# Expert-block phase: token-row prefetch moved to the scalar queue at distance three, block count read before the loops, overflow loop made conditional

A Trainium2 kernel in raw Bass, reviewed for correctness before it was run.

## The reference

~~~python
import numpy as np
import jax
import jax.numpy as jnp
def _softmax(x, axis=-1):
    return jax.nn.softmax(x, axis=axis)
def _gelu(x):
    return jax.nn.gelu(x, approximate=True)
def _silu(x):
    return jax.nn.silu(x)
def _sigmoid(x):
    return jax.nn.sigmoid(x)
def _layernorm(x, axis=-1, eps=1e-05):
    m = jnp.mean(x, axis=axis, keepdims=True)
    v = jnp.var(x, axis=axis, keepdims=True)
    return (x - m) / jnp.sqrt(v + eps)
def _scatter_add(tgt, idx, src, axis=0):
    return tgt.at[idx].add(src)
def _segment_sum(src, seg, n):
    return jax.ops.segment_sum(src, seg, n)
kernel_name = 'mk_early_fusion_d1_tok_img768_r4_aaea8b'
def setup_inputs(seed: int=0):
    np.random.seed(seed)
    _w = jnp.asarray
    def _rec_inputs():
        import jax
        import jax.numpy as jnp
        _rk = jax.random.key(seed)
        x = -0.00016672 + 0.999947 * jax.random.normal(jax.random.fold_in(_rk, 1), (8, 3, 96, 96), jnp.float32)
        txt = 7.79078e-05 + 0.554693 * jax.random.normal(jax.random.fold_in(_rk, 2), (8, 128, 192), jnp.float32)
        return (x, txt)
    x, txt = _rec_inputs()
    def _L0_tok_setup():
        import jax, jax.numpy as jnp
        import numpy as np
        PATCH = 16
        key = jax.random.key(seed)
        k1, k2, k3, k4 = jax.random.split(key, 4)
        B, C, H, W = (64, 3, 96, 96)
        embed_dim = 192
        num_patches = H // PATCH * (W // PATCH)
        patch_flat = PATCH * PATCH * 3
        x = jax.random.normal(k1, (B, C, H, W), dtype=jnp.float32)
        proj_w = jax.random.normal(k2, (embed_dim, patch_flat), dtype=jnp.float32) * 0.02
        proj_b = jax.random.normal(k3, (embed_dim,), dtype=jnp.float32) * 0.02
        pos_embed = jax.random.normal(k4, (1, num_patches, embed_dim), dtype=jnp.float32) * 0.02
        return {'x': x, 'proj_w': proj_w, 'proj_b': proj_b, 'pos_embed': pos_embed}
    _L0_tok_all = _L0_tok_setup()
    _L0_tok_in = {k: v for k, v in _L0_tok_all.items() if k in ('proj_w', 'proj_b', 'pos_embed')}
    del _L0_tok_all
    def _L0_attn_setup():
        import jax, jax.numpy as jnp
        import numpy as np
        import math
        B, S, E = (2, 512, 192)
        H = 12
        V = 50257
        EPS = 1e-05
        def _layernorm(x, w):
            mu = jnp.mean(x, axis=-1, keepdims=True)
            var = jnp.mean(jnp.square(x - mu), axis=-1, keepdims=True)
            return (x - mu) * jax.lax.rsqrt(var + EPS) * w
        key = jax.random.key(seed)
        ks = jax.random.split(key, 7)
        x = jax.random.normal(ks[0], (B, S, E), dtype=jnp.float32)
        e = jax.random.normal(ks[1], (B, S, E), dtype=jnp.float32)
        p = jax.random.normal(ks[2], (B, S, E), dtype=jnp.float32)
        ln_w = jnp.ones((E,), dtype=jnp.float32)
        W_qk = 0.02 * jax.random.normal(ks[3], (H, E), dtype=jnp.float32)
        W_o = 0.02 / math.sqrt(2 * 12) * jax.random.normal(ks[4], (E, H * E), dtype=jnp.float32)
        wte = 0.02 * jax.random.normal(ks[5], (V, E), dtype=jnp.float32)
        return {'x': x, 'e': e, 'p': p, 'ln_w': ln_w, 'W_qk': W_qk, 'W_o': W_o, 'wte': wte}
    _L0_attn_all = _L0_attn_setup()
    _L0_attn_in = {k: v for k, v in _L0_attn_all.items() if k in ('e', 'p', 'ln_w', 'W_qk', 'W_o', 'wte')}
    del _L0_attn_all
    def _L0_ffn_setup():
        import jax, jax.numpy as jnp
        import numpy as np
        B, S, D, F, E = (8, 512, 192, 768, 16)
        CAP = 64
        EPS = 1e-06
        def _switch_moe_block(x, ln_w, w_router, wi, wo):
            var = jnp.mean(jnp.square(x.astype(jnp.float32)), axis=-1, keepdims=True)
            normed = (x * jax.lax.rsqrt(var + EPS)).astype(x.dtype) * ln_w
            logits = jnp.einsum('bsd,de->bse', normed.astype(jnp.float32), w_router.astype(jnp.float32))
            probs = jax.nn.softmax(logits, axis=-1)
            expert_idx = jnp.argmax(probs, axis=-1)
            onehot = jax.nn.one_hot(expert_idx, E, dtype=jnp.float32)
            priority = jnp.cumsum(onehot, axis=1)
            keep = onehot * (priority <= CAP)
            pos = (priority - 1.0).astype(jnp.int32)
            dispatch = keep[..., None] * jax.nn.one_hot(pos, CAP, dtype=jnp.float32)
            expert_in = jnp.einsum('bsec,bsd->becd', dispatch, normed)
            h = jax.nn.relu(jnp.einsum('becd,edf->becf', expert_in, wi))
            expert_out = jnp.einsum('becf,efd->becd', h, wo)
            combined = jnp.einsum('bsec,becd->bsd', dispatch, expert_out)
            routed = jnp.sum(dispatch, axis=(2, 3)) > 0
            next_states = jnp.where(routed[..., None], combined.astype(x.dtype), normed)
            router_prob = jnp.max(probs, axis=-1, keepdims=True).astype(x.dtype)
            return x + router_prob * next_states
        key = jax.random.key(seed)
        k_x, k_r, k_wi, k_wo = jax.random.split(key, 4)
        x = jax.random.normal(k_x, (B, S, D), dtype=jnp.float32)
        ln_w = jnp.ones((D,), dtype=jnp.float32)
        w_router = jax.random.normal(k_r, (D, E), dtype=jnp.float32) * 0.02
        wi = jax.random.normal(k_wi, (E, D, F), dtype=jnp.float32) * D ** (-0.5)
        wo = jax.random.normal(k_wo, (E, F, D), dtype=jnp.float32) * F ** (-0.5)
        return {'x': x, 'ln_w': ln_w, 'w_router': w_router, 'wi': wi, 'wo': wo}
    _L0_ffn_all = _L0_ffn_setup()
    _L0_ffn_in = {k: v for k, v in _L0_ffn_all.items() if k in ('ln_w', 'w_router', 'wi', 'wo')}
    del _L0_ffn_all
    return {'x': x, 'txt': txt, 'L0_tok_proj_w': _L0_tok_in['proj_w'], 'L0_tok_proj_b': _L0_tok_in['proj_b'], 'L0_tok_pos_embed': _L0_tok_in['pos_embed'], 'L0_attn_e': _L0_attn_in['e'], 'L0_attn_p': _L0_attn_in['p'], 'L0_attn_ln_w': _L0_attn_in['ln_w'], 'L0_attn_W_qk': _L0_attn_in['W_qk'], 'L0_attn_W_o': _L0_attn_in['W_o'], 'L0_attn_wte': _L0_attn_in['wte'], 'L0_ffn_ln_w': _L0_ffn_in['ln_w'], 'L0_ffn_w_router': _L0_ffn_in['w_router'], 'L0_ffn_wi': _L0_ffn_in['wi'], 'L0_ffn_wo': _L0_ffn_in['wo']}
def reference(x, txt, L0_tok_proj_w, L0_tok_proj_b, L0_tok_pos_embed, L0_attn_e, L0_attn_p, L0_attn_ln_w, L0_attn_W_qk, L0_attn_W_o, L0_attn_wte, L0_ffn_ln_w, L0_ffn_w_router, L0_ffn_wi, L0_ffn_wo):
    import jax
    import jax.numpy as jnp
    def _L0_tok_ref(x, proj_w, proj_b, pos_embed):
        import jax, jax.numpy as jnp
        import numpy as np
        PATCH = 16
        p = PATCH
        B, C, H, W = x.shape
        x = x.reshape(B, C, H // p, p, W // p, p).transpose(0, 1, 2, 4, 3, 5)
        x = x.reshape(B, C, -1, p * p)
        x = jnp.swapaxes(x, 2, 3)
        x = x.reshape(B, -1, p * p * 3)
        x = jnp.einsum('bnd,ed->bne', x, proj_w) + proj_b
        return x + pos_embed
    def _L0_attn_ref(x, e, p, ln_w, W_qk, W_o, wte):
        import jax, jax.numpy as jnp
        import numpy as np
        import math
        B, S, E = (2, 512, 192)
        H = 12
        V = 50257
        EPS = 1e-05
        def _layernorm(x, w):
            mu = jnp.mean(x, axis=-1, keepdims=True)
            var = jnp.mean(jnp.square(x - mu), axis=-1, keepdims=True)
            return (x - mu) * jax.lax.rsqrt(var + EPS) * w
        xb, sb, eb = x.shape
        xn = _layernorm(x, ln_w)
        avg_wte = jnp.mean(wte, axis=0)
        Q = xn[:, None, :, :] * W_qk[None, :, None, :]
        attn = jnp.einsum('bhse,bhte->bhst', Q, Q) / math.sqrt(eb)
        causal = jnp.tril(jnp.ones((sb, sb), dtype=bool))
        attn = jnp.where(causal[None, None], attn, -jnp.inf)
        attn = jax.nn.softmax(attn, axis=-1)
        Vv = xn[:, None, :, :] - avg_wte[None, None, None, :]
        out = jnp.einsum('bhst,bhte->bhse', attn, Vv)
        N_reg = 1.0 / jnp.arange(1, sb + 1, dtype=jnp.float32)
        out = out * N_reg[None, None, :, None]
        out = out.transpose(0, 2, 1, 3).reshape(xb, sb, H * eb)
        out = out @ W_o.T
        return out
    def _L0_ffn_ref(x, ln_w, w_router, wi, wo):
        import jax, jax.numpy as jnp
        import numpy as np
        B, S, D, F, E = (8, 512, 192, 768, 16)
        CAP = 64
        EPS = 1e-06
        def _switch_moe_block(x, ln_w, w_router, wi, wo):
            var = jnp.mean(jnp.square(x.astype(jnp.float32)), axis=-1, keepdims=True)
            normed = (x * jax.lax.rsqrt(var + EPS)).astype(x.dtype) * ln_w
            logits = jnp.einsum('bsd,de->bse', normed.astype(jnp.float32), w_router.astype(jnp.float32))
            probs = jax.nn.softmax(logits, axis=-1)
            expert_idx = jnp.argmax(probs, axis=-1)
            onehot = jax.nn.one_hot(expert_idx, E, dtype=jnp.float32)
            priority = jnp.cumsum(onehot, axis=1)
            keep = onehot * (priority <= CAP)
            pos = (priority - 1.0).astype(jnp.int32)
            dispatch = keep[..., None] * jax.nn.one_hot(pos, CAP, dtype=jnp.float32)
            expert_in = jnp.einsum('bsec,bsd->becd', dispatch, normed)
            h = jax.nn.relu(jnp.einsum('becd,edf->becf', expert_in, wi))
            expert_out = jnp.einsum('becf,efd->becd', h, wo)
            combined = jnp.einsum('bsec,becd->bsd', dispatch, expert_out)
            routed = jnp.sum(dispatch, axis=(2, 3)) > 0
            next_states = jnp.where(routed[..., None], combined.astype(x.dtype), normed)
            router_prob = jnp.max(probs, axis=-1, keepdims=True).astype(x.dtype)
            return x + router_prob * next_states
        return _switch_moe_block(x, ln_w, w_router, wi, wo)
    h = _L0_tok_ref(x, L0_tok_proj_w, L0_tok_proj_b, L0_tok_pos_embed)
    h = jnp.concatenate([h, txt], axis=1)
    h = h + _L0_attn_ref(_layernorm(h, axis=-1), L0_attn_e, L0_attn_p, L0_attn_ln_w, L0_attn_W_qk, L0_attn_W_o, L0_attn_wte)
    h = h + _L0_ffn_ref(_layernorm(h, axis=-1), L0_ffn_ln_w, L0_ffn_w_router, L0_ffn_wi, L0_ffn_wo)
    return h
_drawn_inputs = setup_inputs
def setup_inputs(seed=0):
    import zlib
    import numpy as np
    out = dict(_drawn_inputs(seed))
    spreads = {'L0_attn_ln_w': (1.0, 0.6), 'L0_ffn_ln_w': (1.0, 0.593)}
    factors = {'L0_tok_proj_b': 3.221,
     'L0_tok_pos_embed': 3.212,
     'L0_attn_W_qk': 64.0,
     'L0_attn_wte': 64.0}
    for name, (base, spread) in spreads.items():
        noise = np.random.default_rng([zlib.crc32(name.encode()), seed]).standard_normal(out[name].shape)
        drawn = base * np.exp(spread * noise) if base else spread * noise
        out[name] = jnp.asarray(drawn.astype(out[name].dtype))
    for name, factor in factors.items():
        out[name] = (out[name] * factor).astype(out[name].dtype)
    return out
~~~

## The kernel before

This version passed the check below.

Parts that the change does not touch are left out, as marked.

~~~python
import numpy as np
import concourse.bass as bass
from concourse import mybir
from contextlib import ExitStack
NBATCH, SEQ, EMB, HEADS = 8, 164, 192, 12
IMG = 36
SA = 128
SB = SEQ - SA
EC = 96
E0, E1 = 128, EMB - 128
HB = 3
NG = HEADS // HB
WCH = HEADS + HEADS // 2
NBT = 3
BP = NBATCH * SB // NBT
SLOTS = NBATCH + NBT
EXP, FF, CAP, T = 16, 768, 64, 112
FC = FF // 128
TOK = NBATCH * SEQ
MAXB = EXP + (TOK - EXP) // T
NSLOT = 4
VOCAB = 50257
WR = 14
WCHUNKS = VOCAB // 128 // WR
WTAIL = VOCAB - 128 * WR * WCHUNKS
WBUF = 2
XBUF = NSLOT
XROWS = (MAXB + 1) * T
ZB = 4
DIV = -(-(1 << 20) // T)
assert (TOK + T) * DIV < 1 << 24 and (TOK + T) * (DIV * T - (1 << 20)) < 1 << 20 and (MAXB + 1) % ZB == 0
D_X, D_BASE, D_RP, D_ROW, DW = 0, EMB, 2 * EMB, 2 * EMB + 1, 2 * EMB + 2
BIG = 1 << 20
C_ID, C_MA, C_MB, C_NA, C_NB, C_NBP = 0, 128, 256, 256 + SEQ, 257 + SEQ, 258 + SEQ
NCST = C_NBP + NBT
C_EM, C_ROW, C_BI = 0, EXP, EXP + SLOTS
C_MAT = C_BI + 1
PAIRS = [(i, b) for i in range(NBT) for b in range(NBATCH) if b * SB < (i + 1) * BP and (b + 1) * SB > i * BP]
M_TRI, M_BB, M_BX, M_BA = 0, 1, 4, 6
NMAT = M_BA + len(PAIRS)
NCST2 = C_MAT + NMAT * 128
NEG = -1e30
GROUPS = [(0, NBATCH - 1, 128), (NBATCH - 1, NBATCH, 128), (NBATCH, SLOTS - 1, BP), (SLOTS - 1, SLOTS, BP)]
def program(nc, patches, projw, projb, pos, txtA, txtB, txtBp, wqk, lnw, lnc, wte, wo_attn,
            flnw, wrt, wi, wo, cst_d, cst2_d, out):
    f32, f32r, bf16, i32 = mybir.dt.float32, mybir.dt.float32r, mybir.dt.bfloat16, mybir.dt.int32
    ALU, ACT = mybir.AluOpType, mybir.ActivationFunctionType
    X = mybir.AxisListType.X
    ds = bass.ds
    xd = nc.dram_tensor("dispatched", (XROWS + 3 * T, DW), f32).ap()
    ctx = ExitStack()
    with ctx:
        def sb(name, shape, dt=f32):
            return ctx.enter_context(nc.sbuf_tensor(name, shape, dt))
        def pb(name):
            return ctx.enter_context(nc.psum_tensor(name, [128, 512], f32))
        def sem(name):
            return ctx.enter_context(nc.semaphore(name))
# ... lines 59 to 64 left out
        H = sb("H", [128, SLOTS, EMB])
# ... lines 66 to 74 left out
        VW = E0 + 3 * E1
# ... lines 76 to 80 left out
        PA, PB = sb("PA", [128, HEADS, SA]), sb("PB", [HB * SB, NG, SEQ])
        PTA = [sb(f"PTA{x}", [128, HEADS, SA], f32r) for x in "HL"]
# ... lines 83 to 88 left out
        WIN, WON = 2 * FC * 128, FC * EMB
# ... lines 90 to 106 left out
        drow = H[:, :, :]
        xb = [Awf[0:T, q * DW:(q + 1) * DW] for q in range(XBUF)]
        ysb = [paf[0:T, p * EMB:(p + 1) * EMB] for p in range(2)]
        yrow = [sb(f"yrow{p}", [T, 1], i32) for p in range(2)]
        xT = paf[0:EC, 2 * EMB:2 * EMB + 2 * T].rearrange("p (k n) -> p k n", k=2)
        hT = Awf[:, XBUF * DW:XBUF * DW + FC * T].rearrange("p (c n) -> p c n", c=FC)
        fst = sb("fst", [128, SLOTS, 6])
        fmv = sb("fmv", [128, SLOTS, 2])
# ... lines 115 to 126 left out
        bex, beC = sb("bex", [128, 2 * EXP]), sb("beC", [128, 1])
        beI = sb("beI", [1, MAXB + 4], i32)
        nbI = sb("nbI", [1, 2], i32)
        posI, dropI = sb("posI", [128, SLOTS], i32), sb("dropI", [128, SLOTS], i32)
        avg = sb("avg", [128, 2])
# ... lines 132 to 139 left out
        bE = pb("bE")
        bJ = pb("bJ")
        cst_in, cst2_in, mat_in, pat_in, txt_in, small_in, late_in, wo_in = (sem(n) for n in
            ("cst_in", "cst2_in", "mat_in", "pat_in", "txt_in", "small_in", "late_in", "wo_in"))
# ... lines 144 to 158 left out
        norm_ready, nT_sum, nT_ready, lg_ready, le_ready, lx_ready = (sem(n) for n in
            ("norm_ready", "nT_sum", "nT_ready", "lg_ready", "le_ready", "lx_ready"))
        oh_ready, rank_ready, kp_ready, grank_ready, pos_ready, tab_ready = (sem(n) for n in
            ("oh_ready", "rank_ready", "kp_ready", "grank_ready", "pos_ready", "tab_ready"))
        jb_used, hc_ready = sem("jb_used"), sem("hc_ready")
        be_ready, be_row = sem("be_ready"), sem("be_row")
        ohz_ready, zero_ready, zero_done, scattered = sem("ohz_ready"), sem("zero_ready"), sem("zero_done"), sem("scattered")
        wi_in, wox_in = ([sem(f"{n}{p}") for p in range(NSLOT)] for n in ("wi_in", "wox_in"))
        x_in = [sem(f"x_in{q}") for q in range(XBUF)]
        xT_sum, xT_ready = sem("xT_sum"), sem("xT_ready")
        h0_sum, h1_sum, h0_ready, h1_ready, y_sum, y_ready = (sem(n) for n in
            ("h0_sum", "h1_sum", "h0_ready", "h1_ready", "y_sum", "y_ready"))
        y_out = [sem(f"y_out{p}") for p in range(2)]
        drop_ready, drop_out, pool_seq, ones_ready = (sem(n) for n in ("drop_ready", "drop_out", "pool_seq", "ones_ready"))
        even_stored, odd_stored = sem("even_stored"), sem("odd_stored")
        def is0(b):
            return isinstance(b, int) and b == 0
        def for_blocks(eng, step):
            for q in range(XBUF):
                step(0, q)
            with eng.Fori(1, EXP // XBUF) as i:
                for q in range(XBUF):
                    step(i, q)
            eng.wait_ge(tab_ready, 1)
            nb = eng.value_load(nbI[0:1, 0:1], min_val=EXP, max_val=MAXB)
            with eng.Fori(EXP // XBUF, (MAXB + XBUF - 1) // XBUF) as i:
                for q in range(XBUF):
                    with eng.If(i * XBUF + q < nb):
                        step(i, q)
            return nb
        JBANK = (bJ, bJ, bO[0])
        def pt_round(q, x, bank):
            if q < 3:
                return PTA[x][:, 4 * q:4 * q + 4, :], bank[:, 0:4 * SA].rearrange("p (h s) -> p h s", h=4)
            if q == 3:
                return PTB0[x][:, :, :], bank[:, 0:HEADS * SB].rearrange("p (h s) -> p h s", h=HEADS)
            return PTB1[x][0:SB, :, :], bank[0:SB, 0:HEADS * SB].rearrange("p (h s) -> p h s", h=HEADS)
        def o_round(b, g):
            if g < 3:
                return oTA[:, 4 * g:4 * g + 4, :], bO[g % 2][:, 0:4 * SA].rearrange("p (h s) -> p h s", h=4)
            return oTB[:, 0:HEADS, ds(b * SB, SB)], bO[1][:, 0:HEADS * SB].rearrange("p (h s) -> p h s", h=HEADS)
        def e_round(b, g):
            if g < 3:
                return oTA[:, HEADS + 2 * g:HEADS + 2 * g + 2, :], bE[:, 0:2 * SA].rearrange("p (h s) -> p h s", h=2)
            return oTB[:, HEADS:WCH, ds(b * SB, SB)], bE[:, 0:6 * SB].rearrange("p (h s) -> p h s", h=6)
        wv = wte[0:128 * WR * WCHUNKS, :].rearrange("(p c r) e -> p c (r e)", p=128, c=WCHUNKS)
        block = ctx.enter_context(nc.Block())
        SPR = 5
        TPB = 6
        LAST = NBATCH - 1
        BANK = (1, 0, 0, 1, 0)
        def t_before(b, q):
            if q == "z":
                return TPB * b + 3
            return TPB * b + 1 + q + (q >= 2 and not (isinstance(b, int) and b == LAST))
        @block.sync
        def _(sp):
# ... lines 216 to 221 left out
            sp.dma_start(wo_sb[:, :, :], wo_attn).then_inc(wo_in, 16)
            for s in range(WBUF):
                sp.dma_start(wchunk[s], wv[:, s, :]).then_inc(wte_first, 16)
            sp.dma_start(H[0:BP, NBATCH:SLOTS, :], txtBp).then_inc(late_in, 16)
            sp.dma_start(cst2[:], cst2_d[:, 0:C_MAT]).then_inc(cst2_in, 16)
            sp.dma_start(wtail[:], wte[VOCAB - WTAIL:VOCAB, :]).then_inc(wtail_in, 16)
            sp.wait_ge(zero_ready, 1)
            for n in range(XROWS // (ZB * T)):
                sp.dma_start(xd[n * ZB * T:(n + 1) * ZB * T, :].rearrange("(p n) e -> p n e", n=ZB),
                             zeros[0:T, :].unsqueeze(1).to_broadcast([T, ZB, DW])).then_inc(zero_done, 16)
            sp.dma_start(mat32, cst2_d[:, C_MAT:NCST2]).then_inc(mat_in, 16)
            sp.wait_ge(acc_ready, 1)
            def weights(e, q):
                sp.dma_start(wi_sb[q], wi[ds(e, 1)].rearrange("x p k c m -> (x p) k c m")).then_inc(wi_in[q], 16)
                sp.dma_start(wo_x[q], wo[ds(e, 1)].rearrange("x p c e -> (x p) c e")).then_inc(wox_in[q], 16)
            def rows(b, q):
                sp.dma_start(xb[q], xd[ds(b * T, T), :]).then_inc(x_in[q], 16)
            for q in range(NSLOT):
                weights(q, q)
            sp.wait_ge(scattered, 16 * SLOTS)
            for q in range(2):
                rows(q, q)
            def block_loads(i, q, extra):
                b = i * XBUF + q
                if not (is0(i) and q < 2):
                    sp.wait_ge(y_ready, b - 1)
                rows(b + 2, (q + 2) % XBUF)
                if extra:
                    with sp.If(b + NSLOT < nb):
                        e = sp.value_load(beI[0:1, ds(b + NSLOT - EXP, 1)], min_val=0, max_val=EXP - 1)
                        sp.wait_ge(y_sum, b + 1)
                        weights(e, q)
                else:
                    sp.wait_ge(y_sum, b + 1)
                    weights(b + NSLOT, q)
            for q in range(XBUF):
                block_loads(0, q, False)
            with sp.Fori(1, EXP // XBUF - 1) as i:
                for q in range(XBUF):
                    block_loads(i, q, False)
            sp.wait_ge(tab_ready, 1)
            nb = sp.value_load(nbI[0:1, 0:1], min_val=EXP, max_val=MAXB)
            for q in range(XBUF - 1):
                block_loads(EXP // XBUF - 1, q, True)
            with sp.If(EXP < nb):
                block_loads(EXP // XBUF - 1, XBUF - 1, True)
            with sp.Fori(EXP // XBUF, (MAXB + XBUF - 1) // XBUF) as i:
                for q in range(XBUF):
                    with sp.If(i * XBUF + q + 1 < nb):
                        block_loads(i, q, True)
            sp.wait_ge(y_out[0], (nb + 1) // 2 * 16)
            sp.sem_inc(even_stored, 1)
            sp.wait_ge(y_out[1], nb // 2 * 16)
            sp.sem_inc(odd_stored, 1)
            sp.wait_ge(drop_out, 16 * SLOTS)
        @block.gpsimd
        def _(pool):
            nc.gpsimd.memset(mhalf[:], -0.5).then_inc(pool_step, 1)
            nc.gpsimd.memset(oh[:, :, :], 0.0).then_inc(ohz_ready, 1)
            nc.gpsimd.memset(kp[:, :, :], 0.0).then_inc(ohz_ready, 1)
            for v in vB:
                nc.gpsimd.memset(v[:, :].bitcast(f32), 0.0).then_inc(vz_ready, 1)
            nc.gpsimd.memset(zB[:, :], 0.0).then_inc(vz_ready, 1)
            for t in PTB1:
                nc.gpsimd.memset(t[:, :, :].rearrange("p h s -> p (h s)").bitcast(f32), 0.0).then_inc(vz_ready, 1)
# ... lines 287 to 289 left out
            nc.gpsimd.memset(zeros[:], 0.0).then_inc(pool_step, 1)
            pool.wait_ge(pool_step, 2)
            nc.gpsimd.memset(zeros[:, D_ROW:D_ROW + 1], float(BIG)).then_inc(zero_ready, 1)
            def rsqrt(y, x, k):
                pool.wait_ge(var_ready, k)
                nc.gpsimd.tensor_tensor(y, x, mhalf[0:y.shape[0], 0:x.shape[1] * x.shape[2]].rearrange("p (a b) -> p a b", a=2),
                                        ALU.pow).then_inc(pow_ready, 1)
            rsqrt(rstd[:, :, 0:2], nmr[:, :, 0:2], 1)
            def weigh(b, n, ks, gs=range(4)):
                pool.wait_ge(t_used, n)
                for g in gs:
                    hs, ss, dst = (slice(4 * g, 4 * g + 4), slice(0, SA), AwA) if g < 3 else (slice(0, HEADS), slice(SA, SEQ), AwB)
# ... lines 302 to 306 left out
            def add_wte(c, s, before):
                if is0(before):
                    pool.wait_ge(wte_first, 16 * WBUF)
                else:
                    pool.wait_ge(wte_in[s], 16 * before)
                    pool.sem_inc(pool_seq, 1)
                pool.dma_start(wchunk[s], wv[:, ds(c, 1), :].rearrange("p c x -> p (c x)"), accum_op=ALU.add,
                               max_dma_last_dim=WR * EMB * 4 // 2).then_inc(wte_in[s], 16)
            def normalise(b, rounds=range(SPR)):
                for r in rounds:
                    pool.wait_ge(rn_ready, SPR * b + r + 1)
                    if r < 3:
                        t, q = PA[:, 4 * r:4 * r + 4, :], rn[:, 4 * r:4 * r + 4]
# ... lines 320 to 322 left out
                    nc.gpsimd.tensor_tensor(t, t, q.unsqueeze(2).to_broadcast(list(t.shape)), ALU.mult).then_inc(p_ready, 1)
            pool.wait_ge(w2_ready, 1)
            weigh(0, 1, (1,))
            add_wte(2, 0, 0)
# ... lines 327 to 329 left out
            def iteration(b, more):
                normalise(b, range(3, SPR))
                for k in range(4):
# ... lines 333 to 342 left out
                    else:
                        normalise(b + 1, (2,))
            with pool.Fori(0, NBATCH - 2) as b:
                iteration(b, True)
            iteration(NBATCH - 2, False)
            normalise(LAST, range(3, SPR))
            j0, j1, n = GROUPS[0]
            pool.wait_ge(c_used, 1)
            pool.wait_ge(j_used, LAST)
            nc.gpsimd.tensor_tensor(H[:, j0:j1, :], H[:, j0:j1, :], cN[:, :].unsqueeze(1).to_broadcast([128, j1 - j0, EMB]),
                                    ALU.add).then_inc(hc_ready, 1)
            for g, (j0, j1, n) in enumerate(GROUPS):
                rsqrt(rsq[0:n, :, j0:j1], var[0:n, :, j0:j1], 3 + g)
            def scatter(j):
                n = 128 if j < NBATCH else BP
                nc.gpsimd.indirect_dma_start(out=xd[:, :], out_offset=bass.IndirectOffsetOnAxis(ap=posI[0:n, j:j + 1], axis=0),
                                             in_=pay[0:n, j, :], in_offset=None, bounds_check=XROWS - 1,
                                             oob_is_err=False).then_inc(scattered, 16)
            def to_out(rows, idx, s):
                nc.gpsimd.indirect_dma_start(out=out[:, :], out_offset=bass.IndirectOffsetOnAxis(ap=idx, axis=0),
                                             in_=rows, in_offset=None, bounds_check=TOK - 1, oob_is_err=False).then_inc(s, 16)
            pool.wait_ge(zero_done, 16 * (XROWS // (ZB * T)))
            pool.wait_ge(pos_ready, 1)
            pool.wait_ge(base_ready, SLOTS - 1)
            for j in range(NBATCH):
                scatter(j)
            pool.wait_ge(pos_ready, 2)
            pool.wait_ge(base_ready, SLOTS)
            for j in range(NBATCH, SLOTS):
                scatter(j)
            pool.wait_ge(drop_ready, 1)
            for j in range(SLOTS):
                n = 128 if j < NBATCH else BP
                to_out(drow[0:n, j, :], dropI[0:n, j:j + 1], drop_out)
            def block_step(i, q):
                pool.wait_ge(y_ready, i * XBUF + q + 1)
                pool.sem_inc(pool_seq, 1)
                to_out(ysb[q % 2], yrow[q % 2][:, 0:1], y_out[q % 2])
            for_blocks(pool, block_step)
        @block.scalar
        def _(act):
            for dst, src in ((posb, pos), (pbb, projb), (w2[:], wqk), (ln96[:], lnw)):
                act.dma_start(dst, src).then_inc(small_in, 16)
            act.dma_start(cst[:], cst_d).then_inc(cst_in, 16)
            act.dma_start(hB[:], txtB).then_inc(txt_in, 16)
            for dst, src in ((lncol[:], lnc), (flnb[:], flnw), (wr_sb[:], wrt)):
                act.dma_start(dst, src).then_inc(late_in, 16)
            act.wait_ge(cst_in, 16)
            nc.scalar.activation(idb[:], ident, ACT.Copy).then_inc(bf_ready, 1)
            nc.scalar.activation(maskA[:], cst[:, C_MA:C_MA + SA], ACT.Copy).then_inc(bf_ready, 1)
            nc.scalar.activation(maskB[:], cst[:, C_MB:C_MB + SEQ], ACT.Copy).then_inc(bf_ready, 1)
            for k in range(2):
                act.wait_ge(emb_ready, k + 1)
                nc.scalar.activation(embT[:, k, :], bO[k][0:EC, 0:NBATCH * IMG], ACT.Copy).then_inc(embT_ready, 1)
            def zt_copy(n, par):
                act.wait_ge(t_ready, n)
                nc.scalar.activation(zT[:, :, :], bT[par][0:EC, 0:2 * SEQ].rearrange("p (k s) -> p k s", k=2),
                                     ACT.Copy).then_inc(t_used, 1)
            def values(b):
                act.wait_ge(z_ready, 2 * (b + 1))
                if not is0(b):
                    act.wait_ge(e_ready, 4 * b)
                for v, z, n in ((vA, zA, 128), (vB, zB, SB)):
                    nc.scalar.activation(v[0][0:n, 0:E0], z[0:n, 0:E0], ACT.Copy)
                    nc.scalar.activation(v[0][0:n, E0 + E1:E0 + 2 * E1], z[0:n, E0:EMB], ACT.Copy).then_inc(v_ready, 1)
            def exps(b, rounds):
                for r in rounds:
                    act.wait_ge(max_ready, SPR * b + r + 1)
                    bank = bS[r % 2]
                    if r < 3:
# ... lines 413 to 423 left out
            def t_copy(b, q):
                act.wait_ge(t_ready, t_before(b, q) + 1)
                dst, src = pt_round(q, 0, bT[BANK[q]])
                nc.scalar.activation(dst, src, ACT.Copy).then_inc(t_used, 1)
            def o_copy(b, g):
                act.wait_ge(o_ready, 4 * b + g + 1)
                dst, src = o_round(b, g)
                nc.scalar.activation(dst, src, ACT.Copy, scale=lncol[:, 0:1]).then_inc(o_used, 1)
            def iteration(b, more=True):
                if is0(b):
                    exps(b, range(3, SPR))
                t_copy(b, 0)
                t_copy(b, 1)
                if not is0(b):
                    exps(b, range(3, SPR))
                if more:
# ... lines 440 to 454 left out
            zt_copy(1, 0)
            act.wait_ge(vz_ready, 9)
            values(0)
            exps(0, range(3))
            act.wait_ge(late_in, 16 * 4)
            iteration(0)
            iteration(1)
            act.wait_ge(mat_in, 16)
            nc.scalar.activation(mat[:, :, :].rearrange("p m s -> p (m s)"), mat32, ACT.Copy).then_inc(mat_ready, 1)
            with act.Fori(2, LAST) as b:
                iteration(b)
            iteration(LAST, False)
            def bases(g):
                act.wait_ge(basepar_ready, g + 1)
                j0, j1, n = GROUPS[g]
                for j in range(j0, j1):
                    nc.scalar.activation(base[0:n, j, :], H[0:n, j, :], ACT.Identity, bias=nmb[0:n, j:j + 1],
                                         scale=rsq1[0:n, j:j + 1]).then_inc(base_ready, 1)
            def nt_copy(done, k, j0, m, n, bank):
                act.wait_ge(nT_sum, done)
                c = min(j0, NBATCH) * 128
                nc.scalar.activation(nT[:, k, c:c + m * n], bank[0:EC, 0:m * n], ACT.Copy).then_inc(nT_ready, 1)
            bases(0)
            for k in range(2):
                nt_copy(k + 1, k, 0, 4, 128, bS[k])
            for k in range(2):
                nt_copy(k + 3, k, 4, 3, 128, bT[k])
            act.wait_ge(nT_sum, 5)
            nc.scalar.activation(nT[:, :, (NBATCH - 1) * 128:NBATCH * 128], bO[1][0:EC, 0:256].rearrange("p (k n) -> p k n", k=2),
                                 ACT.Copy).then_inc(nT_ready, 1)
            bases(1)
            bases(2)
            act.wait_ge(le_ready, 1)
            nc.scalar.activation(lx[:, 0:NBATCH, :], lg[:, 0:NBATCH, :], ACT.Exp).then_inc(lx_ready, 1)
            for k in range(2):
                nt_copy(k + 6, k, NBATCH, NBT, BP, bS[k])
            bases(3)
            act.wait_ge(le_ready, 2)
            nc.scalar.activation(lx[0:BP, NBATCH:SLOTS, :], lg[0:BP, NBATCH:SLOTS, :], ACT.Exp).then_inc(lx_ready, 1)
            def block_step(i, q):
                act.wait_ge(h0_sum, i * XBUF + q + 1)
                nc.scalar.activation(hT[:, 0:4, :], bO[0][:, 0:4 * T].rearrange("p (c n) -> p c n", c=4), ACT.Relu).then_inc(h0_ready, 1)
            for_blocks(act, block_step)
        @block.vector
        def _(dve):
            chain = [0]
            def link(ins):
                chain[0] += 1
                ins.then_inc(dve_step, 1)
                dve.wait_ge(dve_step, chain[0])
            def newton(x, y, t):
                link(nc.vector.tensor_tensor(t, y, y, ALU.mult))
                link(nc.vector.tensor_tensor(t, t, x, ALU.mult))
                link(nc.vector.tensor_scalar(t, t, -0.5, 1.5, ALU.mult, ALU.add))
                link(nc.vector.tensor_tensor(y, y, t, ALU.mult))
            nc.vector.memset(ones[:], 1.0).then_inc(ones_ready, 1)
            nc.vector.memset(one[:], 1.0)
            nc.vector.memset(oneX[:], 1.0)
# ... lines 513 to 520 left out
            def add_patches(j):
                dve.wait_ge(tok_ready, j + 1)
                bank = (bT[0], bE, bJ, bO[1])[j]
                nc.vector.tensor_tensor(H[0:IMG, 2 * j:2 * j + 2, :],
                                        bank[0:IMG, 0:2 * EMB].rearrange("p (b e) -> p b e", b=2),
# ... lines 526 to 547 left out
            def z(b):
                nc.vector.tensor_scalar(zA[:, :], H[:, ds(b, 1), :].rearrange("p b e -> p (b e)"), rstd[:, 0, ds(b, 1)],
                                        nmr[:, 0, ds(b, 1)], ALU.mult, ALU.add).then_inc(z_ready, 1)
                nc.vector.tensor_scalar(zB[0:SB, :], hB[:, ds(b, 1), :].rearrange("p b e -> p (b e)"), rstd[0:SB, 1, ds(b, 1)],
                                        nmr[0:SB, 1, ds(b, 1)], ALU.mult, ALU.add).then_inc(z_ready, 1)
            def row_max(b, r):
                dve.wait_ge(score_ready, SPR * b + r + 1)
                if r < 3:
                    nc.vector.tensor_reduce(negmax[:, 4 * r:4 * r + 4], bS[r % 2][:, :].rearrange("p (h s) -> p h s", h=4),
                                            X, ALU.max, negate=True).then_inc(max_ready, 1)
                else:
                    q = 12 + 2 * (r - 3)
                    nc.vector.tensor_reduce(negmax[0:HB * SB, q:q + 2], bS[r % 2][0:HB * SB, 0:2 * SEQ].rearrange("p (h s) -> p h s", h=2),
                                            X, ALU.max, negate=True).then_inc(max_ready, 1)
            def row_factor(b, r):
                dve.wait_ge(exp_ready, SPR * b + r + 1)
# ... lines 564 to 597 left out
            def residual(b):
                dve.wait_ge(j_ready, b + 1)
                row = H[:, ds(b, 1), :].rearrange("p b e -> p (b e)")
                nc.vector.tensor_tensor(row, bJ[:, 0:EMB], row, ALU.add).then_inc(j_used, 1)
            dve.wait_ge(vz_ready, 3)
            z(0)
# ... lines 604 to 808 left out
            dve.wait_ge(be_row, 1)
            link(nc.vector.tensor_copy(beI[:, 0:MAXB], bS[1][0:1, 0:MAXB]))
            link(nc.vector.tensor_scalar(beI[:, 0:MAXB], beI[:, 0:MAXB], EXP - 1, None, ALU.bitwise_and))
            nc.vector.tensor_scalar(nbI[:, 0:1], cum[0:1, 1, EXP - 1:EXP], 1.0 / T, EXP + 0.25, ALU.mult, ALU.add).then_inc(tab_ready, 1)
            dve.wait_ge(base_ready, SLOTS)
            for j in range(SLOTS):
                n = 128 if j < NBATCH else BP
                nc.vector.scalar_tensor_tensor(drow[0:n, j, :], norm[0:n, j, :], pay[0:n, j, D_RP:D_RP + 1], base[0:n, j, :], ALU.mult, ALU.add)
            link(nc.vector.scalar_tensor_tensor(dropF[:, 0:NBATCH], kept[:, 0:NBATCH], float(BIG), pay[:, 0:NBATCH, D_ROW], ALU.mult, ALU.add))
            link(nc.vector.scalar_tensor_tensor(dropF[0:BP, NBATCH:SLOTS], kept[0:BP, NBATCH:SLOTS], float(BIG), pay[0:BP, NBATCH:SLOTS, D_ROW], ALU.mult, ALU.add))
            nc.vector.tensor_copy(dropI[:, 0:NBATCH], dropF[:, 0:NBATCH])
            nc.vector.tensor_copy(dropI[0:BP, NBATCH:SLOTS], dropF[0:BP, NBATCH:SLOTS]).then_inc(drop_ready, 1)
            def xt_copy(b):
                dve.wait_ge(xT_sum, b + 1)
                nc.vector.tensor_copy(xT, bT[1][0:EC, 0:2 * T].rearrange("p (k n) -> p k n", k=2)).then_inc(xT_ready, 1)
            xt_copy(0)
            def block_step(i, q):
                b, p = i * XBUF + q, q % 2
                dve.wait_ge(h1_sum, b + 1)
                nc.vector.tensor_scalar(hT[:, 4:6, :], bO[1][:, 0:2 * T].rearrange("p (c n) -> p c n", c=2), 0.0, None,
                                        ALU.max).then_inc(h1_ready, 1)
                xt_copy(b + 1)
                if q >= 2 or not is0(i):
                    dve.wait_ge(y_out[p], (i * 2 + q // 2) * 16)
                nc.vector.tensor_copy(yrow[p][:, :], xb[q][:, D_ROW:D_ROW + 1])
                dve.wait_ge(y_sum, b + 1)
                nc.vector.scalar_tensor_tensor(ysb[p], bE[0:T, 0:EMB], xb[q][:, D_RP:D_RP + 1], xb[q][:, D_BASE:D_BASE + EMB],
                                               ALU.mult, ALU.add).then_inc(y_ready, 1)
            for_blocks(dve, block_step)
        @block.tensor
        def _(pe):
            SPLIT = ((0, 0), (1, 0), (0, 1))
            def mm(o, l, r, start=True, stop=True):
                return nc.tensor.matmul(o, l, r, start=start, stop=stop, skip_group_check=True)
            def stay_warm(bank, n):
                for _ in range(n):
                    mm(bank[:, :], ones[:, :], ones[:, :].unsqueeze(1).to_broadcast([128, 4, 128]))
            pe.wait_ge(ones_ready, 1)
            stay_warm(bS[0], 14)
            pe.wait_ge(pat_in, 32)
            for k2 in range(2):
                for k in range(6):
                    last = mm(bO[k2][0:EC, 0:NBATCH * IMG], pw_sb[:, k, k2 * EC:(k2 + 1) * EC], pat_sb[:, k, :], k == 0, k == 5)
                last.then_inc(emb_ready, 1)
            pe.wait_ge(cst_in, 16)
            pe.wait_ge(embT_ready, 2)
            for j in range(4):
                bank = (bT[0], bE, bJ, bO[1])[j]
                for c in range(4):
                    b, k = 2 * j + c // 2, c % 2
                    last = nc.tensor.transpose(bank[0:IMG, c * EC:(c + 1) * EC], embT[:, k, b * IMG:(b + 1) * IMG], ident[0:EC, 0:EC])
                last.then_inc(tok_ready, 1)
            HS = HB * SB
# ... lines 862 to 870 left out
            def score(b, r, first=False):
                bank = bS[r % 2]
                if is0(b):
                    pe.wait_ge(aw0_ready, min(r + 1, 4))
                    pe.wait_ge(aw_ready, min(r + 1, 4))
                else:
                    pe.wait_ge(aw_ready, 8 * b - 4 + min(2 * r + 2, 8))
                if not first:
                    pe.wait_ge(exp_ready, SPR * b + max(r - 1, 0))
                if r < 3:
                    mm(bank[:, :].rearrange("p (h s) -> p h s", h=4), idb[:, :], mask4, True, False)
                    for j in range(4):
                        for k in range(2):
                            last = mm(bank[:, j * SA:(j + 1) * SA], AwA[:, k, 4 * r + j, :], zT[:, k, 0:SA], False, k == 1)
                else:
                    mm(bank[0:HS, 0:2 * SEQ].rearrange("p (h s) -> p h s", h=2), idb[0:HS, 0:HS], mask2, True, False)
                    for j in range(2):
                        q = 2 * (r - 3) + j
# ... lines 889 to 911 left out
            def value(b, g):
                if g == 0:
                    pe.wait_ge(vl_ready, 2 * (b + 1))
                    if is0(b):
                        pe.wait_ge(tok_added, 4)
                        pe.wait_ge(vz_ready, 9)
# ... lines 918 to 1046 left out
            pe.wait_ge(exp_ready, SPR * NBATCH)
            stay_warm(bS[1], 5)
            project(LAST, 0, 4)
            p_transpose(LAST, 4)
# ... lines 1051 to 1061 left out
            def n_transpose(j0, j1, k, bank, c0=0):
                n = 128 if j0 < NBATCH else BP
                for j in range(j0, j1):
                    c = c0 + (j - j0) * n
                    last = nc.tensor.transpose(bank[0:EC, c:c + n], norm[0:n, j, k * EC:(k + 1) * EC], ident[0:n, 0:n])
                return last
            tri = mat[:, M_TRI, :]
            def batch_rank(B):
                pe.wait_ge(oh_ready, B + 1)
                if not B:
                    pe.wait_ge(j_used, NBATCH)
                    mm(bJ[:, 0:NBATCH * EXP], tri, oh[:, 0:NBATCH, :].rearrange("p j x -> p (j x)")).then_inc(rank_ready, 1)
                    return
                for i in range(NBT):
                    o = bO[1][0:BP, i * EXP:(i + 1) * EXP]
                    mm(o, mat[:, M_BB + i, 0:BP], oh[:, NBATCH + i, :], True, False)
                    if i:
                        mm(o, mat[:, M_BX + i - 1, 0:BP], oh[:, NBATCH + i - 1, :], False, False)
# ... lines 1080 to 1083 left out
            def expert_rank(B):
                pe.wait_ge(kp_ready, B + 1)
                gk, end = bT[0], (SLOTS + 1) * EXP
                lo, hi = (NBATCH, SLOTS) if B else (0, NBATCH)
                mm(gk[:, lo * EXP:hi * EXP], tri, kp[:, lo:hi, :].rearrange("p j x -> p (j x)"), not B, False)
                for j in range(lo, hi):
                    last = mm(gk[:, (j + 1) * EXP:end].rearrange("p (j x) -> p j x", x=EXP), ones[:, :],
# ... lines 1091 to 1105 left out
            pe.wait_ge(norm_ready, 2)
            n_transpose(7, 8, 0, bO[1])
            n_transpose(7, 8, 1, bO[1], 128).then_inc(nT_sum, 1)
            logits(7, 8, 5)
            pe.wait_ge(mat_ready, 1)
            batch_rank(0)
            expert_rank(0)
            pe.wait_ge(norm_ready, len(GROUPS))
            for k in range(2):
                n_transpose(NBATCH, SLOTS, k, bS[k]).then_inc(nT_sum, 1)
            logits(NBATCH, SLOTS, 7)
            batch_rank(1)
            expert_rank(1)
            pe.wait_ge(be_ready, 1)
            mm(bS[1][0:1, 0:MAXB], beC[:, 0:1], ident[:, 0:MAXB]).then_inc(be_row, 1)
            stay_warm(bJ, 32)
            def x_transpose(q, at):
                pe.wait_ge(x_in[q], at)
                for k in range(2):
                    last = nc.tensor.transpose(bT[1][0:EC, k * T:(k + 1) * T], xb[q][:, k * EC:(k + 1) * EC], ident[0:T, 0:T])
                last.then_inc(xT_sum, 1)
            x_transpose(0, 16)
            def block_step(i, q):
                b, turn = i * XBUF + q, (i + 1) * 16
                pe.wait_ge(xT_ready, b + 1)
                pe.wait_ge(wi_in[q], turn)
                for c in range(FC):
                    bank, cc = (bO[0], c) if c < 4 else (bO[1], c - 4)
                    for k in range(2):
                        last = mm(bank[:, cc * T:(cc + 1) * T], wi_sb[q][:, k, c, :], xT[:, k, :], k == 0, k == 1)
                    if c == 3:
                        last.then_inc(h0_sum, 1)
                last.then_inc(h1_sum, 1)
                x_transpose((q + 1) % XBUF, (i + 1 + (q + 1) // XBUF) * 16)
                pe.wait_ge(wox_in[q], turn)
                pe.wait_ge(h0_ready, b + 1)
                if not (is0(i) and q == 0):
                    pe.wait_ge(y_ready, b)
                for c in range(FC):
                    if c == 4:
                        pe.wait_ge(h1_ready, b + 1)
                    last = mm(bE[0:T, 0:EMB], hT[:, c, :], wo_x[q][:, c, :], c == 0, c == FC - 1)
                last.then_inc(y_sum, 1)
            for_blocks(pe, block_step)
def constants():
    p = np.arange(128)
    c = np.zeros((128, NCST), np.float32)
    c[:, C_ID:C_ID + 128] = np.eye(128)
    c[:, C_MA:C_MA + SA] = np.where(p[None, :] > p[:, None], NEG, 0)
    c[:, C_MB:C_MB + SEQ] = np.where(np.arange(SEQ)[None, :] > SA + p[:, None] % SB, NEG, 0)
    c[:, C_NA] = 1.0 / (p + 1)
    c[:, C_NB] = 1.0 / (SA + p % SB + 1)
    for i in range(NBT):
        c[:, C_NBP + i] = -1.0 / (SA + (i * BP + p) % SB + 1)
    d = np.zeros((128, C_MAT), np.float32)
    d[:, C_EM:C_EM + EXP] = np.arange(EXP) - EXP
    for j in range(NBATCH):
        d[:, C_ROW + j] = j * SEQ + p
    for i in range(NBT):
# ... lines 1165 to 1169 left out
    def batch(i):
        return np.where(p < BP, (i * BP + p) // SB, -1 - i)
    for i in range(NBT):
        same = batch(i)[:, None] == batch(i)[None, :]
# ... lines 1174 to 1176 left out
    for n, (i, b) in enumerate(PAIRS):
        m[:, M_BA + n] = (batch(i) == b)[None, :]
    return c, np.concatenate([d, m.reshape(128, NMAT * 128)], 1)
def kernel(**inputs):
    import concourse.bacc as bacc
    from concourse.bass_utils import run_bass_kernel_spmd as run
    a = {k: np.asarray(v) for k, v in inputs.items()}
    con = np.ascontiguousarray
    P, G = 16, 6
# ... lines 1186 to 1209 left out
    args = [nc.dram_tensor("in_" + k, v.shape, mybir.dt.from_np(v.dtype), kind="ExternalInput").ap() for k, v in arrays.items()]
    out = nc.dram_tensor("out", (TOK, EMB), mybir.dt.float32, kind="ExternalOutput").ap()
    program(nc, *args, out)
    r = run(nc, [{"in_" + k: v for k, v in arrays.items()}], core_ids=[0])
    return r.results[0]["out"].reshape(NBATCH, SEQ, EMB)
~~~

## The change

The row loads for the expert blocks move from the sync queue to the scalar queue and run three blocks ahead, so they no longer sit behind the weight loads. Each engine reads the block count once before its loops instead of in the middle of them. The overflow loop is skipped altogether when no expert needs a second block. The tensor engine's warm-up before the first block is lengthened to cover the wait for the first rows.

~~~diff
--- before.py
+++ after.py
@@ -172,21 +172,24 @@
         drop_ready, drop_out, pool_seq, ones_ready = (sem(n) for n in ("drop_ready", "drop_out", "pool_seq", "ones_ready"))
         even_stored, odd_stored = sem("even_stored"), sem("odd_stored")
         def is0(b):
             return isinstance(b, int) and b == 0
-        def for_blocks(eng, step):
+        def count_blocks(eng):
+            eng.wait_ge(tab_ready, 1)
+            return eng.value_load(nbI[0:1, 0:1], min_val=EXP, max_val=MAXB)
+        def for_blocks(eng, nb, step):
             for q in range(XBUF):
                 step(0, q)
             with eng.Fori(1, EXP // XBUF) as i:
                 for q in range(XBUF):
                     step(i, q)
-            eng.wait_ge(tab_ready, 1)
-            nb = eng.value_load(nbI[0:1, 0:1], min_val=EXP, max_val=MAXB)
-            with eng.Fori(EXP // XBUF, (MAXB + XBUF - 1) // XBUF) as i:
-                for q in range(XBUF):
-                    with eng.If(i * XBUF + q < nb):
-                        step(i, q)
-            return nb
+            with eng.If(EXP < nb):
+                with eng.Fori(EXP // XBUF, (MAXB + XBUF - 1) // XBUF) as i:
+                    for q in range(XBUF):
+                        with eng.If(i * XBUF + q < nb):
+                            step(i, q)
+        def rows(eng, b, q):
+            eng.dma_start(xb[q], xd[ds(b * T, T), :]).then_inc(x_in[q], 16)
         JBANK = (bJ, bJ, bO[0])
         def pt_round(q, x, bank):
             if q < 3:
                 return PTA[x][:, 4 * q:4 * q + 4, :], bank[:, 0:4 * SA].rearrange("p (h s) -> p h s", h=4)
@@ -233,20 +236,16 @@
             sp.wait_ge(acc_ready, 1)
             def weights(e, q):
                 sp.dma_start(wi_sb[q], wi[ds(e, 1)].rearrange("x p k c m -> (x p) k c m")).then_inc(wi_in[q], 16)
                 sp.dma_start(wo_x[q], wo[ds(e, 1)].rearrange("x p c e -> (x p) c e")).then_inc(wox_in[q], 16)
-            def rows(b, q):
-                sp.dma_start(xb[q], xd[ds(b * T, T), :]).then_inc(x_in[q], 16)
             for q in range(NSLOT):
                 weights(q, q)
             sp.wait_ge(scattered, 16 * SLOTS)
-            for q in range(2):
-                rows(q, q)
+            for q in range(XBUF - 1):
+                rows(sp, q, q)
+            nb = count_blocks(sp)
             def block_loads(i, q, extra):
                 b = i * XBUF + q
-                if not (is0(i) and q < 2):
-                    sp.wait_ge(y_ready, b - 1)
-                rows(b + 2, (q + 2) % XBUF)
                 if extra:
                     with sp.If(b + NSLOT < nb):
                         e = sp.value_load(beI[0:1, ds(b + NSLOT - EXP, 1)], min_val=0, max_val=EXP - 1)
                         sp.wait_ge(y_sum, b + 1)
@@ -258,18 +257,16 @@
                 block_loads(0, q, False)
             with sp.Fori(1, EXP // XBUF - 1) as i:
                 for q in range(XBUF):
                     block_loads(i, q, False)
-            sp.wait_ge(tab_ready, 1)
-            nb = sp.value_load(nbI[0:1, 0:1], min_val=EXP, max_val=MAXB)
             for q in range(XBUF - 1):
                 block_loads(EXP // XBUF - 1, q, True)
             with sp.If(EXP < nb):
                 block_loads(EXP // XBUF - 1, XBUF - 1, True)
-            with sp.Fori(EXP // XBUF, (MAXB + XBUF - 1) // XBUF) as i:
-                for q in range(XBUF):
-                    with sp.If(i * XBUF + q + 1 < nb):
-                        block_loads(i, q, True)
+                with sp.Fori(EXP // XBUF, (MAXB + XBUF - 1) // XBUF) as i:
+                    for q in range(XBUF):
+                        with sp.If(i * XBUF + q + 1 < nb):
+                            block_loads(i, q, True)
             sp.wait_ge(y_out[0], (nb + 1) // 2 * 16)
             sp.sem_inc(even_stored, 1)
             sp.wait_ge(y_out[1], nb // 2 * 16)
             sp.sem_inc(odd_stored, 1)
@@ -369,17 +366,18 @@
             pool.wait_ge(pos_ready, 2)
             pool.wait_ge(base_ready, SLOTS)
             for j in range(NBATCH, SLOTS):
                 scatter(j)
+            nb = count_blocks(pool)
             pool.wait_ge(drop_ready, 1)
             for j in range(SLOTS):
                 n = 128 if j < NBATCH else BP
                 to_out(drow[0:n, j, :], dropI[0:n, j:j + 1], drop_out)
             def block_step(i, q):
                 pool.wait_ge(y_ready, i * XBUF + q + 1)
                 pool.sem_inc(pool_seq, 1)
                 to_out(ysb[q % 2], yrow[q % 2][:, 0:1], y_out[q % 2])
-            for_blocks(pool, block_step)
+            for_blocks(pool, nb, block_step)
         @block.scalar
         def _(act):
             for dst, src in ((posb, pos), (pbb, projb), (w2[:], wqk), (ln96[:], lnw)):
                 act.dma_start(dst, src).then_inc(small_in, 16)
@@ -490,12 +488,17 @@
                 nt_copy(k + 6, k, NBATCH, NBT, BP, bS[k])
             bases(3)
             act.wait_ge(le_ready, 2)
             nc.scalar.activation(lx[0:BP, NBATCH:SLOTS, :], lg[0:BP, NBATCH:SLOTS, :], ACT.Exp).then_inc(lx_ready, 1)
+            nb = count_blocks(act)
             def block_step(i, q):
-                act.wait_ge(h0_sum, i * XBUF + q + 1)
+                b = i * XBUF + q
+                act.wait_ge(h0_sum, b + 1)
                 nc.scalar.activation(hT[:, 0:4, :], bO[0][:, 0:4 * T].rearrange("p (c n) -> p c n", c=4), ACT.Relu).then_inc(h0_ready, 1)
-            for_blocks(act, block_step)
+                if not (is0(i) and q == 0):
+                    act.wait_ge(y_ready, b)
+                rows(act, b + XBUF - 1, (q + XBUF - 1) % XBUF)
+            for_blocks(act, nb, block_step)
         @block.vector
         def _(dve):
             chain = [0]
             def link(ins):
@@ -820,8 +823,9 @@
             nc.vector.tensor_copy(dropI[0:BP, NBATCH:SLOTS], dropF[0:BP, NBATCH:SLOTS]).then_inc(drop_ready, 1)
             def xt_copy(b):
                 dve.wait_ge(xT_sum, b + 1)
                 nc.vector.tensor_copy(xT, bT[1][0:EC, 0:2 * T].rearrange("p (k n) -> p k n", k=2)).then_inc(xT_ready, 1)
+            nb = count_blocks(dve)
             xt_copy(0)
             def block_step(i, q):
                 b, p = i * XBUF + q, q % 2
                 dve.wait_ge(h1_sum, b + 1)
@@ -833,9 +837,9 @@
                 nc.vector.tensor_copy(yrow[p][:, :], xb[q][:, D_ROW:D_ROW + 1])
                 dve.wait_ge(y_sum, b + 1)
                 nc.vector.scalar_tensor_tensor(ysb[p], bE[0:T, 0:EMB], xb[q][:, D_RP:D_RP + 1], xb[q][:, D_BASE:D_BASE + EMB],
                                                ALU.mult, ALU.add).then_inc(y_ready, 1)
-            for_blocks(dve, block_step)
+            for_blocks(dve, nb, block_step)
         @block.tensor
         def _(pe):
             SPLIT = ((0, 0), (1, 0), (0, 1))
             def mm(o, l, r, start=True, stop=True):
@@ -1117,9 +1121,10 @@
             batch_rank(1)
             expert_rank(1)
             pe.wait_ge(be_ready, 1)
             mm(bS[1][0:1, 0:MAXB], beC[:, 0:1], ident[:, 0:MAXB]).then_inc(be_row, 1)
-            stay_warm(bJ, 32)
+            nb = count_blocks(pe)
+            stay_warm(bJ, 56)
             def x_transpose(q, at):
                 pe.wait_ge(x_in[q], at)
                 for k in range(2):
                     last = nc.tensor.transpose(bT[1][0:EC, k * T:(k + 1) * T], xb[q][:, k * EC:(k + 1) * EC], ident[0:T, 0:T])
@@ -1145,9 +1150,9 @@
                     if c == 4:
                         pe.wait_ge(h1_ready, b + 1)
                     last = mm(bE[0:T, 0:EMB], hT[:, c, :], wo_x[q][:, c, :], c == 0, c == FC - 1)
                 last.then_inc(y_sum, 1)
-            for_blocks(pe, block_step)
+            for_blocks(pe, nb, block_step)
 def constants():
     p = np.arange(128)
     c = np.zeros((128, NCST), np.float32)
     c[:, C_ID:C_ID + 128] = np.eye(128)
~~~

## The check

The check is the build for the chip, then a run in the instruction-level simulator with its race detector on. The run must end, and the outputs must be finite and agree with the reference within bounds. The ways it can end:

A. it passes
B. a data race: two accesses to the same memory (SBUF, PSUM or DRAM) that nothing orders, a PSUM bank conflict among them
C. a semaphore race: a wait that different increments can meet, or an increment or clear that is not ordered with a wait and can change what the wait sees
D. deadlock or hang: instructions wait on each other for ever, whether the build finds the cycle, the simulator stops, or the run times out
E. NaN or inf turns up in an output or on the way
F. wrong values: finite, but they differ from the reference by more than the check allows
G. a read of memory that was never written or still holds another tile's data, or an access out of bounds
H. the build refuses the kernel: no space, an operand or instruction that the hardware rules do not allow, or a check of the builder such as low-precision accumulation
I. the chip stops the program with an error

## The review, before the run

The constants are `MAXB` = 16 + 1296//112 = 27, `XROWS` = 28·112, `XBUF` = `NSLOT` = 4, and `xd` holds 31·112 rows.

**Row buffers `xb[q]`.** At step b the scalar engine loads block b+3 into slot (q+3)%4, which held block b-1. That slot has these readers:
- The PE transpose of block b-1, which DVE observes through `xT_sum`.
- DVE's `yrow` copy, followed by the `scalar_tensor_tensor` that raises `y_ready` to b.

`act.wait_ge(y_ready, b)` therefore covers both. The margin equals the old one, which waited for b-1 and refilled the slot of block b-2. Step 0 has no such wait, but it fills slot 3 for the first time.

**Order against the scatter.** Step 0's load reads `xd` without waiting on `scattered` directly. The chain is `scattered`, SP's load of block 0, `x_in[0]`, the transpose, `xT_ready`, `h0_sum`, then ACT. `act.wait_ge(h0_sum, b + 1)` stands before the load. The same chain covers the older attention contents of `Awf`. This place deserves the least trust, because the load inherits its order from a wait written before the activation.

**Counts on `x_in`.** SP loads blocks 0 to 2 and ACT loads blocks 3 to nb+2. Block 16 is the fifth load on `x_in[0]`, and PE asks for (3+2)·16 = 80. The second increment of any slot follows `y_ready` for its previous block, so PE has already passed the earlier wait. SP and ACT increments on one semaphore cannot be confused.

**Deadlock.** ACT at step b gives `h0_ready` before it blocks on `y_ready` ≥ b.
- `y_ready` = b needs `y_sum` = b, which needs ACT's step b-1.
- It also needs the transpose of block b, whose rows were issued at ACT step b-3 or by SP.
- PE's last transpose, of block nb, was loaded at step nb-3.

No cycle closes.

**Early `tab_ready` waits.** DVE raises it from `nbI`, after `be_row` and before `drop_ready`. ACT has by then issued `bases(3)` and the last exponential. Pool has issued every scatter, and PE has issued the `be_row` matmul. SP's remaining work is not needed to reach `tab_ready`. `beI` is linked before `nbI`, so SP's later expert loads are covered.

**Bounds and unwritten rows.** The largest static index is 6·4+3+3 = 30, so the slice ends at row 31·112, exactly the size of `xd`. Only blocks 0 to 27 are zeroed, so reading blocks 28 or 29 needs nb of 26 or 27. With 1312 tokens over 16 experts the mean is 82 against T = 112. A count near 16 to 20 is expected, giving a last load near block 22. The extra blocks are never used in arithmetic.

**Unconsumed loads.** Blocks nb+1 and nb+2 are fetched but no engine waits for them. No later wait uses those semaphores and no later access touches those slots. The final output path runs after they are issued. The residual risk is a checker that objects to an unobserved DMA at the end.

**Weights.** SP still waits `y_sum` ≥ b+1 before refilling slot q, so losing its `y_ready` waits exposes nothing. Fixed loads cover experts 0 to 15, and later ones are guarded by `b + NSLOT < nb`.

**Control flow.** `If(EXP < nb)` skips only steps whose inner guards would be false. SP's merged branch is equivalent: if nb is 16, no step with b+1 < nb remains. The nested `Fori` and `If` forms were already in use, though not in this nesting.

**PSUM.** The 56 warm-up matmuls write `bJ`, whose rank reader finished before `be_ready`. `bT[1]` and `bE` keep their old orders. No arithmetic or dtype changes.

Chances: A 78%, B 6%, C 4%, D 4%, E 1%, F 1%, G 3%, H 2%, I 1%.

Forecast: A.

## The result

The version failed with a semaphore race.

~~~text
SemaphoreRace: The program ends on core 0 but no engine of the core is ordered after these semaphore increments. Wait for each on core 0 before the program ends (a plain Pool drain also waits for Pool's own DMAs):
  semaphore $182 x_in1: Activation (I-1146) (incremented it to 80)
  semaphore $183 x_in2: Activation (I-1158) (incremented it to 80)
~~~

## The repair

A later version passed the same check. Against the failing version:

~~~diff
--- before.py
+++ after.py
@@ -484,26 +484,45 @@
             bases(2)
             act.wait_ge(le_ready, 1)
             nc.scalar.activation(lx[:, 0:NBATCH, :], lg[:, 0:NBATCH, :], ACT.Exp).then_inc(lx_ready, 1)
             for k in range(2):
                 nt_copy(k + 6, k, NBATCH, NBT, BP, bS[k])
             bases(3)
             act.wait_ge(le_ready, 2)
             nc.scalar.activation(lx[0:BP, NBATCH:SLOTS, :], lg[0:BP, NBATCH:SLOTS, :], ACT.Exp).then_inc(lx_ready, 1)
             nb = count_blocks(act)
+            def hidden(b):
+                act.wait_ge(h0_sum, b + 1)
+                nc.scalar.activation(hT[:, 0:4, :], bO[0][:, 0:4 * T].rearrange("p (c n) -> p c n", c=4), ACT.Relu).then_inc(h0_ready, 1)
             def block_step(i, q):
                 b = i * XBUF + q
-                act.wait_ge(h0_sum, b + 1)
-                nc.scalar.activation(hT[:, 0:4, :], bO[0][:, 0:4 * T].rearrange("p (c n) -> p c n", c=4), ACT.Relu).then_inc(h0_ready, 1)
+                hidden(b)
                 if not (is0(i) and q == 0):
                     act.wait_ge(y_ready, b)
                 rows(act, b + XBUF - 1, (q + XBUF - 1) % XBUF)
-            for_blocks(act, nb, block_step)
+            LASTI = EXP // XBUF - 1
+            for q in range(XBUF):
+                block_step(0, q)
+            with act.Fori(1, LASTI) as i:
+                for q in range(XBUF):
+                    block_step(i, q)
+            for q in range(2):
+                block_step(LASTI, q)
+            for q in range(2, XBUF):
+                hidden(LASTI * XBUF + q)
+            with act.If(EXP < nb):
+                with act.Fori(EXP // XBUF, (MAXB + XBUF - 1) // XBUF) as i:
+                    for q in range(XBUF):
+                        with act.If(i * XBUF + q < nb):
+                            b = i * XBUF + q
+                            act.wait_ge(y_ready, b - 2)
+                            rows(act, b + 1, (q + 1) % XBUF)
+                            hidden(b)
         @block.vector
         def _(dve):
             chain = [0]
             def link(ins):
                 chain[0] += 1
                 ins.then_inc(dve_step, 1)
                 dve.wait_ge(dve_step, chain[0])
             def newton(x, y, t):
                 link(nc.vector.tensor_tensor(t, y, y, ALU.mult))
~~~

## Which parts matter

Each of these was run through the same check:

- only the part of the repair at lines 493 to 496 (from `def block_step(i, q):`) of the failing version: failed with a semaphore race, as before

## Why

The fault is that the scalar engine issues two row loads per run that no engine ever waits for. These lines cause it:

- `rows(act, b + XBUF - 1, (q + XBUF - 1) % XBUF)` sits in a `block_step` that `for_blocks(act, nb, block_step)` runs for every b from 0 to nb-1. SP loads blocks 0 to 2 and ACT loads blocks 3 to nb+2.
- The waits on `x_in` are all in PE's `x_transpose`. `x_transpose(0, 16)` covers block 0, and step b covers block b+1. PE therefore observes blocks 0 to nb, and blocks nb+1 and nb+2 are left over.

The earlier version stopped exactly at nb. SP loaded b+2 at step b. Step 15 was guarded by `with sp.If(EXP < nb):` and later steps by `sp.If(i * XBUF + q + 1 < nb)`. The change kept a lookahead but dropped the matching stop.

The counts in the message fix nb:

- Slot 1 holds blocks 1, 5, 9, 13 and 17, so 80 is block 17's increment.
- Slot 2 holds blocks 2, 6, 10, 14 and 18, so 80 is block 18's increment.
- The two leftovers are 17 and 18 only for nb = 16.

Block 17 is issued at step 14 (i=3, q=2, slot (2+3)%4 = 1). Block 18 is issued at step 15 (q=3, slot 2). PE's highest waits on those slots are for blocks 13 and 14, at 64. Slot 0 is clean: step 15 of PE calls `x_transpose(0, 80)`, which observes block 16. Slot 3 ends with block 15 at 64, which PE's step 14 observes. This gives exactly the two semaphores named.

The repair removes the loads. ACT now runs `block_step` for steps 0 to 13, which load blocks 3 to 16. Steps 14 and 15 run only `hidden(LASTI * XBUF + q)`. In the overflow loop, step b does `act.wait_ge(y_ready, b - 2)` and then `rows(act, b + 1, (q + 1) % XBUF)`. The last load is therefore block nb, which PE waits for. The reused slot held block b-3, whose last reader raises `y_ready` to b-2. This cures the fault: the unobserved increments no longer exist.

Splitting out `hidden` and calling it in `block_step` does nothing by itself. The run with only lines 493 to 496 changed failed as before, because the loop still loaded through nb+2. The deciding part is the replacement of `for_blocks(act, nb, block_step)`. It was not run alone, and it calls `hidden`, so it needs the other part to exist.

The passing version keeps the rest of the change: loads on the scalar queue, the early `count_blocks`, the conditional overflow loop, and `stay_warm(bJ, 56)`. None of these is the fault.

The evidence does not settle two things. At nb = 16 the repaired overflow loop is skipped, so its new waits are supported only by reading the code. Keeping the extra loads and waiting for them at the end would follow the tool's own advice, but was not run.

## On a chip

The outputs would probably be right, since by the code no instruction reads blocks nb+1 and nb+2 and no later access in this program uses their slots. The program could still end with a load writing SBUF or raising `x_in` afterwards: the Trainium skill, "DMA: Bandwidth & Descriptors", makes the full completion count the only sign that data has landed and asks that a DMA semaphore be 0 at first use. What a late increment would do to a following program is not shown by any run.

## The review in hindsight

The review found the cause and then chose the wrong letter. Under "Unconsumed loads" it wrote "Blocks nb+1 and nb+2 are fetched but no engine waits for them", and it named "a checker that objects to an unobserved DMA at the end" as residual risk, yet gave C 4%.

The step that went wrong is "The final output path runs after they are issued." That takes issue for completion, and for block nb+2 the code does not order even the issue: at step nb-1 ACT raises `h0_ready` before `rows`, and nothing in the last output waits for that load to be issued. No engine waits for those two increments, in the output path or elsewhere, so nothing at the end is ordered after them. "No later wait uses those semaphores" was offered as a reason for safety, but it is the fault itself.

The code before the change suggested that trailing DMAs mattered. Its guard `i * XBUF + q + 1 < nb` stopped the loads exactly at the last block PE waits for. SP also ends with waits on `y_out[0]`, `y_out[1]` and `drop_out`, so the output DMAs are observed before the program ends. Comparing the old last load (nb) with the new one (nb+2), against PE's last wait (nb), would have shown that the change itself added increments that no engine waits for, which this check reports as a semaphore race.

## What to carry to other kernels

When a prefetch distance changes, or a prefetch moves to another engine's loop, recount the last load against the last wait for each semaphore, not only the steady state. A load that nobody reads still raises its semaphore, and this check refuses a program that ends with no engine ordered after that increment. Trim the loop so that loads and waits end on the same block. A guard in the old loop that looks off by one may be what made the two ends meet.
